# Transformer layer: modulated norms, windowed grouped-query attention, top-2 mixture of experts

A Trainium2 kernel in raw Bass, and a series of changes to it. Each change is traced through the code, then its result is given.

Every engine runs its own program, and Tensor, Scalar, Vector and Pool each walk the same list of slots, in which 64 attention units overlap with normalisation, projections and routing. The table `RING` places the projection, transpose and routing entries in slots; each fills one of two PSUM banks, `ring[n % 2]`, and a query or key is then rotated, split into a high part by Scalar and a low part by Vector, and used by `scores`. Negative slots form a prologue that also splits `wq` and `wo` and fills `gates` from the four `modulation` products. After the slot loop, routed rows pass through the experts in slots of 128 rows, and Pool scatters the results for the final sum. Buffers are reused throughout, and only counted semaphores and each engine's program order keep reads and writes apart.

## The inputs

The reference program's inputs, by name, type and shape:

~~~text
L0_attn_x: float32 [2, 1024, 256]
L0_attn_Wq: float32 [256, 2048]
L0_attn_bq: float32 [2048]
L0_attn_Wk: float32 [256, 512]
L0_attn_bk: float32 [512]
L0_attn_Wv: float32 [256, 512]
L0_attn_bv: float32 [512]
L0_attn_Wo: float32 [2048, 256]
L0_attn_bo: float32 [256]
L0_ffn_w_gate: float32 [256, 8]
L0_ffn_w1: float32 [8, 256, 512]
L0_ffn_w3: float32 [8, 256, 512]
L0_ffn_w2: float32 [8, 512, 256]
L0_c: float32 [2, 256]
L0_wmod: float32 [256, 1536]
~~~

## The kernel

This version passes the check below. Parts that the changes do not touch are left out, as marked.

~~~python
import math
from contextlib import ExitStack
import numpy as np
import concourse.bass as bass
from concourse import mybir
from concourse.alu_op_type import AluOpType as ALU
B, S, E = 2, 1024, 256
NQ, NKV, HD = 16, 4, 128
HG = NQ // NKV
WINDOW = 64
NX, TOPK, INNER = 8, 2, 512
SOFTCAP, EPS = 30.0, 1e-5
P = 128
EC = E // P
TILES = S // P
ALL = B * TILES
TOKENS = B * S
HALF = TILES // 2
W_SCALE = 64.0
P_SCALE = 64.0
K_SCALE = 1.0 / math.sqrt(HD)
MASKED = -1e30
REGION = TOKENS + P
ROWS = NX * REGION + P
UNUSED_ROW = NX * REGION
SLOTS = 40
ROW = 2 * E + 2
SKIP = TOPK * TOKENS
HALVES = ALL // HALF
PER_HALF = NKV * HALF
UNITS = HALVES * PER_HALF
FIRST_SLOT, LAST_SLOT = -10, (HALVES - 1) * PER_HALF + 33
Q_AHEAD = 6
def ring_entries():
    at = {}
    for i, pair in enumerate([[("ln", 0, 0), ("ln", 0, 1)], [], [("k", 0, 0), ("v", 0, 0)],
                              [("v", 0, 1), ("v", 0, 2)], [("v", 0, 3), ("q", 0, 0)], [("q", 1, 0), ("q", 2, 0)],
                              [("q", 3, 0), ("q", 4, 0)], [("q", 5, 0)]]):
        at[FIRST_SLOT + 1 + i] = pair
    for k in range(UNITS - Q_AHEAD):
        at[k] = [("q", k + Q_AHEAD, 0)]
    for j, k in enumerate((1, 2, 7)):
        at[k].append(("k", 0, j + 1))
    for H in range(1, HALVES):
        first = PER_HALF * H
        for kind, slots in (("ln", (-17, -16)), ("v", (-13, -12, -11, -10)), ("k", (-7, -5, -4, -3))):
            for j, d in enumerate(slots):
                at.setdefault(first + d, []).append((kind, H, j))
    for H in range(HALVES):
        for d, e in ((23, ("lt", H, 0)), (24, ("lt", H, 1)), (26, ("lg", H, 0)), (30, ("rk", H, 0))):
            at.setdefault(PER_HALF * H + d, []).append(e)
    return at
RING = ring_entries()
assert max(map(len, RING.values())) <= 2
ORDER = [e for k in sorted(RING) for e in RING[k]]
ENTRIES = len(ORDER)
NTH = {e: n for n, e in enumerate(ORDER)}
VAL_AT = {e: n for n, e in enumerate(e for e in ORDER if e[0] == "v")}
ROPED = [e for e in ORDER if e[0] in "qk"]
SPLIT = [e for e in ORDER if e[0] in ("q", "k", "ln")]
NSPLIT = len(SPLIT)
ON_POOL = [e for k in sorted(RING) for e in RING[k] if e[0] in "qk" and k >= 0 and (e[0] == "k" or len(RING[k]) == 1)]
ON_VECTOR = [e for e in ROPED if e not in ON_POOL]
NZ, NA = 3, 4
NORMS = sorted([(FIRST_SLOT, "in", 0)] + [(PER_HALF * H - (19 if H == 1 else 22), "in", H) for H in range(1, HALVES)]
               + [(PER_HALF * H + 20, "out", H) for H in range(HALVES)])
NORM_AT = {slot: n for n, (slot, _, _) in enumerate(NORMS)}
X_ORDER = [0, 1, 2, 3, 4, 5, 6, 8, 10, 11, 12, 7, 9] + list(range(13, 3 * NX))
SPLIT_X = {59: [0], 60: [1], 61: [2], 62: [3], 63: [4], 64: [5, 6], 65: [7, 8], 66: [9, 10], 68: [11],
           69: [12, 13, 14], 73: [15, 16, 17]}
LATE_X = 18
assert sorted(X_ORDER) == list(range(3 * NX)) and sum(SPLIT_X.values(), []) == list(range(LATE_X))
ROPE_IN = 16 * 5
SMALL_IN = 16 * 11
POOL_READY = 7
def layer_kernel(nc, x, wq, bq, wk, bk, wv, bv, wo, bo, w_gate, w1, w3, w2, c_t, wmod,
# ... lines 77 to 79 left out
    ACT = mybir.ActivationFunctionType
    X = mybir.AxisListType.X
    routed = nc.dram_tensor("routed", [ROWS, ROW], f16).ap()
    results = nc.dram_tensor("results", [TOPK * TOKENS, E], f32).ap()
    with ExitStack() as ctx:
        def sb(name, shape, dt):
            return ctx.enter_context(nc.sbuf_tensor(name, shape, dt))
        def sem(name):
            return ctx.enter_context(nc.semaphore(name))
        PER_X = 6 * 1024
        region = sb("region", [P, NX * PER_X], f16)
        taken = [0]
        def carve(cols):
            at = taken[0]
            taken[0] += cols
            assert taken[0] <= NX * PER_X
            return region[:, at:at + cols]
# ... lines 97 to 100 left out
        KEYS = WINDOW + S
# ... lines 102 to 147 left out
        G = [P, HALF, NX]
# ... lines 149 to 171 left out
        NST = 8
        def xst(n):
            return (stage, xstage, arot_stage, q_stage)[n % NST // 2][:, n % 2, :]
# ... lines 175 to 189 left out
        PAIRS = ALL // 2
        pair = region[:, 0:PAIRS * TOPK * 2 * E * 2].bitcast(f32).rearrange(
            "p (a k t n) -> p a k t n", a=PAIRS, k=TOPK, t=2)
        def bank(name):
            return ctx.enter_context(nc.psum_tensor(name, [P, 512], f32))
# ... lines 195 to 297 left out
        def slot_list():
            return range(FIRST_SLOT, LAST_SLOT + 1)
        def norm_in(H):
            return xn if H == 0 else stage[:, 0, :].rearrange("p (t n) -> p t n", t=HALF)
        def tail_at(k, d):
            return next((H for H in range(HALVES) if k == PER_HALF * H + d), None)
        SPLIT_AT = {e: n for n, e in enumerate(SPLIT)}
        ROPED_AT = {e: n for n, e in enumerate(ROPED)}
        def rotated(e):
            return (s_rotated_pool, ON_POOL.index(e) + 1) if e in ON_POOL else (s_rotated, ON_VECTOR.index(e) + 1)
        def bias_of(e):
            kind, i, j = e
            return (i % PER_HALF) // HALF * HG + i % HG if kind == "q" else NQ + j
        def dest(e, s):
            kind, i, j = e
            src = arot[:, SPLIT_AT[e] % NA, :]
            if kind == "q":
                return (q_s[:, i // 4 % 2, s, :, i % 4, :], src.rearrange("p (t q) -> p t q", q=64))
            if kind == "k":
                return keys[:, j, s, WINDOW + 512 * (i % 2):WINDOW + 512 * (i % 2 + 1)], src
            return hT[:, s, j, 512 * (i % 2):512 * (i % 2 + 1)], src
        @block.sync
        def _(sp):
# ... lines 321 to 323 left out
            wmod_v = wmod.rearrange("(c p) n -> p c n", p=P)
            sp.dma_start(wmod_s[:, :, 0:512], wmod_v[:, :, 0:512]).then_inc(s_cols_in, 16)
            sp.dma_start(ident_f[:, :], ident).then_inc(s_ident_in, 16)
            sp.dma_start(wk_f, wk.rearrange("(c p) n -> p c n", p=P)).then_inc(s_wkv_in[0], 16)
# ... lines 328 to 331 left out
            sp.dma_start(wq_f, wq.rearrange("(c p) n -> p c n", p=P)).then_inc(s_wq_in, 16)
            sp.dma_start(wmod_s[:, :, 512:1536], wmod_v[:, :, 512:1536]).then_inc(s_wmod_in, 16)
            for dst, src in ((masks[:, :, :].bitcast(u16), mask_t), (ident_h[:, :], ident16),
                             (ident_b[:, :].bitcast(u16), identb),
# ... lines 336 to 344 left out
            for i in range(4):
                if i >= 2:
                    sp.wait_ge(s_wo_lo, i - 1)
                sp.dma_start(stage[:, i % 2, :].rearrange("p (h n) -> p h n", h=4),
                             wo[4 * i * HD:4 * (i + 1) * HD, :].rearrange("(h p) n -> p h n", p=P)
# ... lines 350 to 361 left out
            def load_expert(n):
# ... lines 363 to 370 left out
                src = ((w1, w3)[w][e].rearrange("(c p) n -> p c n", p=P) if w < 2
                       else w2[e].rearrange("(c p) n -> p c n", p=P))
                sp.dma_start(xst(n).rearrange("p (c n) -> p c n", c=EC if w < 2 else INNER // P),
                             src).then_inc(s_stage_in[n % NST], 16)
            for n in range(3 * NX):
# ... lines 376 to 378 left out
            for e in range(NX):
                row = nc.sync.value_load(counts_i[0:1, e:e + 1], min_val=0, max_val=ROWS - P)
                sp.dma_start(routed[bass.ds(row, P), :], pad[:, :]).then_inc(s_pads_written, 16)
            sp.wait_ge(s_routed_rows, HALVES * TOPK * HALF * 16)
            sp.wait_ge(s_pads_written, 16 * (NX + 1))
            sp.wait_ge(s_slots_ready, 1)
            sp.wait_ge(s_expert_lo, 3 * NX - 2)
            def load_slot(i, a, first):
                row = nc.sync.value_load(slot_ri[0:1, bass.ds(i * 4 + a, 1)] if not isinstance(i, int)
                                         else slot_ri[0:1, a:a + 1], min_val=0, max_val=ROWS - P)
                if not first:
                    sp.wait_ge(s_y_written[a % 2], (i * 2 + a // 2 - 1) * 16)
                sp.dma_start(x_rows[:, a, :], routed[bass.ds(row, P), :]).then_inc(s_slot_in[a], 16)
            for a in range(4):
                load_slot(0, a, True)
            with sp.Fori(1, SLOTS // 4) as i:
                for a in range(4):
                    load_slot(i, a, False)
            for a in range(2):
                sp.wait_ge(s_y_written[a], SLOTS // 2 * 16)
            res_v = results.rearrange("(k t p) n -> p k t n", k=TOPK, p=P)
            out_v = out.rearrange("(t p) n -> p t n", p=P)
            for n in range(PAIRS):
                for k in range(TOPK):
                    sp.dma_start(pair[:, n, k, :, :], res_v[:, k, 2 * n:2 * n + 2, :]).then_inc(s_pair_in[n], 16)
            for n in range(PAIRS):
                sp.wait_ge(s_summed_up, n + 1)
                sp.dma_start(out_v[:, 2 * n:2 * n + 2, :], x_s[:, 2 * n:2 * n + 2, :]).then_inc(s_out_written, 16)
            sp.wait_ge(s_out_written, 16 * PAIRS)
        @block.tensor
        def _(pe):
            mm = nc.tensor.matmul
            def three(out_ap, lhs, rhs, first, last):
                mm(out_ap, lhs(0), rhs(0), start=first, stop=False)
                mm(out_ap, lhs(0), rhs(1), start=False, stop=False)
                return mm(out_ap, lhs(1), rhs(0), start=False, stop=last)
            pe.wait_ge(s_cols_in, 16)
            pe.wait_ge(s_silu_done, 1)
            for v in range(4):
                for c in range(EC):
                    last = mm(score[0][:, B * v:B * (v + 1)], wmod_s[:, c, v * P:(v + 1) * P], silu_c[:, c, :],
                              start=(c == 0), stop=(c == EC - 1))
            last.then_inc(s_mod_cols, 1)
            def modulation(i):
                if i == 0:
                    pe.wait_ge(s_wmod_in, 16)
                    pe.wait_ge(s_wide_done, 1)
                for c in range(EC):
                    last = mm((t_ps, o_ps, y_ps[0], y_ps[1])[i][:, :], wide_c[:, c, i // 2, :],
                              wmod_s[:, c, 512 * (i % 2 + 1):512 * (i % 2 + 2)], start=(c == 0), stop=(c == EC - 1))
                last.then_inc(s_mod_wide, 1)
            def entry(e):
                kind, i, j = e
                n = NTH[e]
                bank = ring[n % 2]
                if n >= 2:
                    pe.wait_ge(s_ring_freed, n - 1)
                if kind == "ln":
                    if i == 0:
                        pe.wait_ge(s_ident_in, 16)
                    pe.wait_ge(s_normed, i + 1)
                    for t in range(HALF):
                        last = nc.tensor.transpose(bank[:, t * P:(t + 1) * P], norm_in(i)[:, t, j * P:(j + 1) * P],
                                                   ident_f[:, :])
                elif kind in "kq":
                    half = i if kind == "k" else i // PER_HALF
                    cols = slice(half % 2 * 512, (half % 2 + 1) * 512)
                    if kind == "k":
                        w, at = wk_s, j * HD
                        if e == ("k", 0, 0):
                            pe.wait_ge(s_wkv_lo, 1)
                    else:
                        w, at = wq_s, bias_of(e) * HD
                        if i == 0:
                            pe.wait_ge(s_wq_lo, 2 * EC)
                    pe.wait_ge(s_split_lo, SPLIT_AT[("ln", half, 1)] + 1)
                    for c in range(EC):
                        last = three(bank[:, :], lambda s: w[:, s, c, at:at + HD],
                                     lambda s: hT[:, s, c, cols], c == 0, c == EC - 1)
                elif kind == "v":
                    at = (i % 2 * HALF + j) * P
                    rows = slice(at, at + P)
                    if e == ("v", 0, 0):
                        pe.wait_ge(s_wkv_lo, 2)
                    pe.wait_ge(s_split_lo, SPLIT_AT[("ln", i, 1)] + 1)
                    for c in range(EC):
                        last = three(bank[:, :], lambda s: hT[:, s, c, rows], lambda s: wv_s[:, s, c, :],
                                     c == 0, c == EC - 1)
                elif kind == "lt":
                    pe.wait_ge(s_h2_done, i + 1)
                    for t in range(2):
                        for c in range(EC):
                            last = nc.tensor.transpose(bank[:, (2 * t + c) * P:(2 * t + c + 1) * P],
                                                       xn[:, 2 * j + t, c * P:(c + 1) * P], ident_f[:, :])
                elif kind == "lg":
                    pe.wait_ge(s_ring_freed, NTH[("lt", i, 1)] + 1)
                    for t in range(HALF):
                        for c in range(EC):
                            at = (2 * (t % 2) + c) * P
                            last = mm(bank[:, t * NX:(t + 1) * NX], h2T[:, t // 2, at:at + P], wg_s[:, c, :],
                                      start=(c == 0), stop=(c == EC - 1))
                else:
                    pe.wait_ge(s_shifted_s, i + 1)
                    width = (HALF + 1) * NX
                    mm(bank[:, 0:width], lower_h[:, :], chosen[:, :, :].rearrange("p t n -> p (t n)"),
                       start=True, stop=False)
                    for t in range(HALF):
                        m = HALF - t
                        last = mm(bank[:, (t + 1) * NX:width].rearrange("p (t n) -> p t n", n=NX), ones_h[:, :],
                                  chosen[:, t:t + 1, :].to_broadcast([P, m, NX]), start=False, stop=(m == 1))
                last.then_inc(s_ring_filled, 1)
            def where(k):
                h = k // PER_HALF
                return h, k // HALF % NKV, HALF * (h % 2) + k % HALF
            def scores(k):
                h, g, t = where(k)
                if k >= 2:
                    pe.wait_ge(s_exped, k - 1)
                if k == 0:
                    pe.wait_ge(s_small_in, SMALL_IN)
                    pe.wait_ge(s_pool_ready, POOL_READY)
                if k % 4 == 0:
                    need = max(SPLIT_AT[("q", k + 3, 0)], SPLIT_AT[("k", h, g)])
                    pe.wait_ge(s_split_lo, need + 1)
                bank = score[k % 2]
                mm(bank[:, :], ident_b[:, :], masks[:, 1 if t == 0 else 0, :], start=True, stop=False)
                for blk in range(2):
                    for hp in range(2):
                        cols = bank[:, (2 * blk + hp) * P:(2 * blk + hp + 1) * P]
                        def kk(s):
                            if blk:
                                at = WINDOW + t * P
                                return keys[:, g, s, at:at + P]
                            v = keys[:, g, s, 0:P]
                            return bass.AP(v.tensor, v.offset + WINDOW + t * P,
                                           [list(v.ap[0]), [-WINDOW, 2], [1, WINDOW]])
                        def qq(s):
                            return q_s[:, k // 4 % 2, s, 2 * (t % HALF) + blk, 2 * hp:2 * hp + 2, :].rearrange(
                                "p h q -> p (h q)")
                        mm(cols, qq(0), kk(0), start=False, stop=False)
                        mm(cols, qq(0), kk(1), start=False, stop=False)
                        last = mm(cols, qq(1), kk(0), start=False, stop=(blk == 1 and hp == 1))
                last.then_inc(s_scored, 1)
            def transposed(k):
                pe.wait_ge(s_normalized, k + 1)
                if k == 0:
                    pe.wait_ge(s_wide_taken, 4)
                if k >= 1:
                    pe.wait_ge(s_pT_lo, k)
                for j in range(4):
                    last = nc.tensor.transpose(t_ps[:, j * P:(j + 1) * P], probs[:, k % 2, j, :], ident_f[:, :])
                last.then_inc(s_probs_t, 1)
# ... lines 531 to 545 left out
            def project(k):
                h, g, t = where(k)
                u = k % 4
                pe.wait_ge(s_att_lo, k + 1)
                if h >= 1 and g == 0 and u % 2 == 0:
                    pe.wait_ge(s_y_taken, 2 * h - 1 + u // 2)
                if k == 0:
                    pe.wait_ge(s_wo_lo, 4)
                cols = y_ps[u // 2][:, (u % 2) * E:(u % 2 + 1) * E]
                for n in range(HG):
                    for i, (sa, sw) in enumerate(((0, 0), (0, 1), (1, 0))):
                        last = mm(cols, att[:, k % 2, sa, n, :], wo_s[:, sw, g * HG + n, :],
                                  start=(g == 0 and n == 0 and i == 0 and u % 2 == 0),
                                  stop=(g == 3 and n == 3 and i == 2), skip_group_check=True)
                last.then_inc(s_projected, 1)
            for k in slot_list():
                if 0 <= k < UNITS:
                    scores(k)
                for e in RING.get(k, ()):
                    entry(e)
                if -7 <= k < -3:
                    modulation(k + 7)
                if 0 <= k - 1 < UNITS:
                    transposed(k - 1)
                if 0 <= k - 2 < UNITS:
                    attend(k - 2)
                if 0 <= k - 3 < UNITS:
                    project(k - 3)
            pe.wait_ge(s_expert_lo, 3 * NX)
            pe.wait_ge(s_slots_ready, 1)
            x_ps, it_ps, d_ps = ring[0], t_ps, o_ps
            x_ps_h = x_ps[:, :].bitcast(f16)
            def rows_t(s, i, a, first):
# ... lines 579 to 585 left out
            def up(s, a, early):
# ... lines 587 to 591 left out
                for w, (bank, done) in enumerate(((score[a % 2], s_up_ps), (y_ps[a % 2], s_gate_ps))):
# ... lines 593 to 596 left out
                    last.then_inc(done, 1)
            def inner_t(s, a, first):
                pe.wait_ge(s_inner_done, s + 1)
                if not first:
                    pe.wait_ge(s_innerT_lo, s)
                for q in range(4):
                    last = nc.tensor.transpose(it_ps[:, q * P:(q + 1) * P], inner[:, a % 2, q * P:(q + 1) * P],
                                               ident_f[:, :])
                last.then_inc(s_innerT_ps, 1)
            def down(s, a, first):
                e = nc.tensor.value_load(slot_xi[0:1, bass.ds(s, 1)] if not isinstance(s, int)
                                         else slot_xi[0:1, s:s + 1], min_val=0, max_val=NX - 1)
                pe.wait_ge(s_innerT_lo, s + 1)
                if not first:
                    pe.wait_ge(s_y_out, s)
                for c in range(INNER // P):
                    last = three(d_ps[:, 0:E], lambda q: innerT[:, a % 2, q, c * P:(c + 1) * P],
                                 lambda q: region[:, bass.ds(e * PER_X + 4 * 1024 + q * 1024 + c * E, E)],
                                 c == 0, c == INNER // P - 1)
                last.then_inc(s_down_ps, 1)
            def slot(i, a, head):
                s = i * 4 + a
                rows_t(s, i, a, head and a == 0)
                if not head or a >= 2:
                    down(s - 2, a - 2, head and a == 2)
                if not head or a >= 1:
                    inner_t(s - 1, a - 1, head and a == 1)
                up(s, a, head and a < 2)
            for a in range(4):
                slot(0, a, True)
            with pe.Fori(1, SLOTS // 4) as i:
                for a in range(4):
                    slot(i, a, False)
            down(SLOTS - 2, 0, False)
            inner_t(SLOTS - 1, 1, False)
            down(SLOTS - 1, 1, False)
        @block.scalar
        def _(act):
            A = nc.scalar.activation
            act.wait_ge(s_c_in, 16)
            A(silu_c[:, :, :], c_s[:, :, :], ACT.Silu).then_inc(s_silu_done, 1)
            def split_wkv(i):
                act.wait_ge(s_wkv_in[i], 16)
                A((wk_s, wv_s)[i][:, 0], (wk_f, wv_f)[i], ACT.Copy, scale=(W_SCALE * K_SCALE, W_SCALE)[i]
                  ).then_inc(s_wkv_hi, 1)
            def split_wq(c):
                if c == 0:
                    act.wait_ge(s_wq_in, 16)
                for n in range(2):
                    A(wq_s[:, 0, c, n * 1024:(n + 1) * 1024], wq_f[:, c, n * 1024:(n + 1) * 1024],
                      ACT.Copy, scale=W_SCALE).then_inc(s_wq_hi, 1)
            def split_wo(i):
                act.wait_ge(s_wo_in[i % 2], 16 * (i // 2 + 1))
                A(wo_s[:, 0, 4 * i:4 * (i + 1), :], stage[:, i % 2, :].rearrange("p (h n) -> p h n", h=4),
                  ACT.Copy, scale=W_SCALE).then_inc(s_wo_hi, 1)
            split_wkv(0)
            split_wkv(1)
            act.wait_ge(s_scaled_bias, 1)
            def split_expert(n):
# ... lines 656 to 665 left out
                at = m // 3 * PER_X + m % 3 * 2048
                A(region[:, at:at + 1024], xst(n), ACT.Copy, scale=W_SCALE).then_inc(s_expert_hi, 1)
            def swap(e):
                r, n = ROPED_AT[e], NTH[e]
# ... lines 670 to 678 left out
            for k in slot_list():
                if 0 <= k - 2 < UNITS:
                    u = k - 2
                    act.wait_ge(s_probs_t, u + 1)
                    if u >= 2:
                        act.wait_ge(s_att_ps, u - 1)
                    A(pT[:, u % 2, 0, :], t_ps[:, :], ACT.Copy, scale=P_SCALE).then_inc(s_pT_hi, 1)
                if 0 <= k - 3 < UNITS:
                    u = k - 3
# ... lines 688 to 701 left out
                for e in RING.get(k, ()):
                    if e[0] in "qk":
                        swap(e)
                    elif e[0] == "v":
                        act.wait_ge(s_ring_filled, NTH[e] + 1)
                        if e[1] >= 2:
                            act.wait_ge(s_att_ps, PER_HALF * (e[1] - 1))
                            if e[1] % 2 == 0 and e[2] == 3:
                                act.wait_ge(s_att_ps, PER_HALF * (e[1] - 1) + 1)
                        A(vals[:, 0, e[1] % 2 * HALF + e[2], :], ring[NTH[e] % 2][:, :], ACT.Copy,
                          scale=1 / W_SCALE).then_inc(s_val_hi, 1)
                for e in RING.get(k - 1, ()):
                    if e in SPLIT_AT:
                        if e[0] == "ln":
                            act.wait_ge(s_ring_freed, NTH[e] + 1)
                        else:
                            turned_sum, value = rotated(e)
                            act.wait_ge(turned_sum, value)
                        if e == ("q", 0, 0):
                            act.wait_ge(s_mod_wide, 4)
                        if e[0] == "q" and e[1] >= 8:
                            act.wait_ge(s_scored, e[1] // 4 * 4 - 4)
                        if e[0] == "k" and e[1] >= 2:
                            last_use = (PER_HALF * (e[1] - 1) + HALF * e[2] if e[1] % 2 == 0
                                        else PER_HALF * (e[1] - 2) + HALF * e[2] + 3)
                            act.wait_ge(s_scored, last_use + 1)
                        dst, src = dest(e, 0)
                        A(dst, src, ACT.Copy).then_inc(s_split_hi, 1)
                if k in (-8, -7):
                    split_wq(k + 8)
                if -6 <= k < -2:
                    split_wo(k + 6)
                if -7 <= k < -3:
                    bb, v = divmod(k + 7, 2)
                    act.wait_ge(s_mod_wide, k + 8)
                    A(gates[:, 2 * v:2 * v + 2, bb, :],
                      (t_ps, o_ps, y_ps[0], y_ps[1])[k + 7][:, :].rearrange("p (v n) -> p v n", v=2),
                      ACT.Copy).then_inc(s_wide_taken, 1)
                h = tail_at(k, 23)
                if h is not None:
                    act.wait_ge(s_h2_done, h + 1)
                    if h:
                        act.wait_ge(s_routed_rows, h * 128)
                    A(pay[:, :, 0:E], xn[:, :, :], ACT.Copy).then_inc(s_pay_hi, 1)
                h = tail_at(k, 27)
                if h is not None:
                    act.wait_ge(s_ring_freed, NTH[("lg", h, 0)] + 1)
# ... lines 749 to 755 left out
            for n in range(LATE_X, 3 * NX):
                split_expert(n)
            def inner_hi(s, a, early):
                act.wait_ge(s_innerT_ps, s + 1)
                if not early:
                    act.wait_ge(s_down_ps, s - 1)
                A(innerT[:, a % 2, 0, :], t_ps[:, :], ACT.Copy).then_inc(s_innerT_hi, 1)
            def result(s, half, a, early):
                act.wait_ge(s_down_ps, s + 1)
                if not early:
                    act.wait_ge(s_y_written[a % 2], half * 16)
                A(y_s[:, a % 2, :], o_ps[:, 0:E], ACT.Copy, scale=1 / W_SCALE).then_inc(s_y_out, 1)
            def slot(i, a, head):
                s = i * 4 + a
                if not head or a >= 1:
                    inner_hi(s - 1, a - 1, head and a < 3)
                if not head or a >= 2:
                    result(s - 2, i * 2 + a // 2 - 1, a - 2, head)
                act.wait_ge(s_up_ps, s + 1)
                if not head or a >= 2:
                    act.wait_ge(s_inner_done, s - 1)
                A(silu_g[:, a % 2, :], score[a % 2][:, :], ACT.Silu, scale=1 / W_SCALE
                  ).then_inc(s_silu_g_done, 1)
            for a in range(4):
                slot(0, a, True)
            with act.Fori(1, SLOTS // 4) as i:
                for a in range(4):
                    slot(i, a, False)
            result(SLOTS - 2, SLOTS // 2 - 1, 0, False)
            inner_hi(SLOTS - 1, 1, False)
            result(SLOTS - 1, SLOTS // 2 - 1, 1, False)
            for n in range(PAIRS):
                act.wait_ge(s_pair_in[n], 32)
                for t in range(2):
                    last = A(pair[:, n, 0, t, :], pair[:, n, 0, t, :], ACT.Copy,
                             scale=weight[:, 0, 2 * n + t:2 * n + t + 1])
                last.then_inc(s_first_done, 1)
        @block.vector
        def _(dve):
            V = nc.vector
            done = [0]
            def link(ins):
                done[0] += 1
                ins.then_inc(s_vector_step, 1)
                dve.wait_ge(s_vector_step, done[0])
            S_ = V.scalar_tensor_tensor
            dve.wait_ge(s_silu_done, 1)
            for c in range(EC):
                last = V.tensor_copy(wide_c[:, c], silu_c[:, c, :].unsqueeze(2).to_broadcast([P, B, P]))
            last.then_inc(s_wide_done, 1)
            def modulation_and_biases():
                dve.wait_ge(s_mod_cols, 1)
# ... lines 808 to 816 left out
            def split_wk():
                dve.wait_ge(s_wkv_hi, 1)
                S_(wk_s[:, 1], wk_f, W_SCALE * K_SCALE, wk_s[:, 0], ALU.mult, ALU.subtract).then_inc(s_wkv_lo, 1)
            def split_wv():
                dve.wait_ge(s_wkv_hi, 2)
                S_(wv_s[:, 1], wv_f, W_SCALE, wv_s[:, 0], ALU.mult, ALU.subtract).then_inc(s_wkv_lo, 1)
            def split_wq(c):
                for n in range(2):
                    dve.wait_ge(s_wq_hi, 2 * c + n + 1)
                    S_(wq_s[:, 1, c, n * 1024:(n + 1) * 1024], wq_f[:, c, n * 1024:(n + 1) * 1024], W_SCALE,
                       wq_s[:, 0, c, n * 1024:(n + 1) * 1024], ALU.mult, ALU.subtract).then_inc(s_wq_lo, 1)
            def split_wo(i):
                dve.wait_ge(s_wo_hi, i + 1)
                S_(wo_s[:, 1, 4 * i:4 * (i + 1), :], stage[:, i % 2, :].rearrange("p (h n) -> p h n", h=4), W_SCALE,
                   wo_s[:, 0, 4 * i:4 * (i + 1), :], ALU.mult, ALU.subtract).then_inc(s_wo_lo, 1)
            def form_gates(i):
                gv = gates_flat[:, (0, 3)[i // 4 % 2], :]
# ... lines 834 to 849 left out
            def split_expert(n):
                dve.wait_ge(s_expert_hi, n + 1)
                at = X_ORDER[n] // 3 * PER_X + X_ORDER[n] % 3 * 2048
                S_(region[:, at + 1024:at + 2048], xst(n), W_SCALE, region[:, at:at + 1024],
                   ALU.mult, ALU.subtract).then_inc(s_expert_lo, 1)
            def xt(t, n=1):
                return x_flat[:, t * E:(t + n) * E]
            def statistics(n):
                _, which, H = NORMS[n]
                if which == "in":
                    dve.wait_ge(s_x_in[H], 16)
                else:
                    dve.wait_ge(s_y_done, 2 * H + 2)
                for i in range(HALF):
                    last = V.bn_stats(stats[:, i, :], xt(HALF * H + i))
                link(last)
                for i in range(HALF):
                    last = V.bn_aggr(mean_var[:, i, :], stats[:, i, :])
                link(last)
                V.tensor_scalar(var_eps[:, :], mean_var[:, :, 1], EPS, None, ALU.add).then_inc(s_variance, 1)
            def normalize(n):
                _, which, H = NORMS[n]
                dve.wait_ge(s_rstd_done, n + 1)
                if which == "in":
                    if H == 1:
                        dve.wait_ge(s_wo_lo, 3)
                    for i in range(HALF):
                        last = V.tensor_scalar(norm_in(H)[:, i, :], xt(HALF * H + i), mean_var[:, i, 0:1],
                                               rstd[:, i:i + 1], ALU.subtract, ALU.mult)
                    last.then_inc(s_normed, 1)
                else:
                    for i in range(HALF):
                        last = S_(xn[:, i, :], xt(HALF * H + i), mean_var[:, i, 0:1], gates[:, 2, H // 2, :],
                                  ALU.subtract, ALU.mult)
                    last.then_inc(s_scaled, 1)
            def modulate(H):
                dve.wait_ge(s_scaled, H + 1)
                for i in range(HALF):
                    last = S_(xn[:, i, :], xn[:, i, :], rstd[:, i:i + 1], gates[:, 1, H // 2, :], ALU.mult, ALU.add)
                last.then_inc(s_h2_done, 1)
            def take(e):
# ... lines 891 to 922 left out
            def rotate(e):
                r, a = ROPED_AT[e], arot[:, SPLIT_AT[e] % NA, :]
                dve.wait_ge(s_turned, r + 1)
                dve.wait_ge(s_ring_freed, NTH[e] + 1)
                V.tensor_tensor(a, a, zrot[:, r % NZ, :], ALU.add).then_inc(s_rotated, 1)
            def low(e):
                dve.wait_ge(s_split_hi, SPLIT_AT[e] + 1)
                (hi, src), (lo, _) = dest(e, 0), dest(e, 1)
                V.tensor_tensor(lo, src, hi, ALU.subtract).then_inc(s_split_lo, 1)
            def residual(h, q):
                dve.wait_ge(s_projected, PER_HALF * h + 12 + 2 * q + 2)
                dve.wait_ge(s_residual, HALF * h + 2 * q + 2)
                ga2 = gates[:, 0, h // 2, :].unsqueeze(1).to_broadcast([P, 2, E])
# ... lines 936 to 950 left out
            def gate_choice(h):
                dve.wait_ge(s_capped_s, h + 1)
                pick(one1, capped[:, :, :])
                V.tensor_tensor(shifted[:, :, :], capped[:, :, :], best[:, :].unsqueeze(2).to_broadcast(G),
                                ALU.subtract)
                link(S_(tmp[:, :, :], one1[:, :, :], -4.0, capped[:, :, :], ALU.mult, ALU.add))
            def second_choice(h):
                pick(one2, tmp[:, :, :])
                V.tensor_tensor(chosen[:, 0:HALF, :], one1[:, :, :], one2[:, :, :], ALU.add
                                ).then_inc(s_shifted_s, 1)
# ... lines 961 to 979 left out
            def row_max(k):
                if 0 <= k < UNITS:
                    dve.wait_ge(s_scored, k + 1)
                    V.tensor_reduce(neg_max[:, k % 2, :], score[k % 2][:, :].rearrange("p (j n) -> p j n", j=4),
                                    X, ALU.max, negate=True).then_inc(s_maxed, 1)
            for k in slot_list():
# ... lines 986 to 1008 left out
                if not hurry:
                    for e in RING.get(k - 1, ()):
                        take(e)
                if 0 <= k < UNITS:
                    dve.wait_ge(s_exped, k + 1)
                    V.reciprocal(inv_sum[:, k % 2, :], row_sum[:, k % 2, :]).then_inc(s_summed, 1)
                for e in RING.get(k - 1, ()):
                    if e in ON_VECTOR:
                        rotate(e)
                for e in RING.get(k - 2, ()):
                    if e in SPLIT_AT:
                        low(e)
                if k == -8:
                    split_wv()
                if k in (-7, -6):
                    split_wq(k + 7)
                if -5 <= k < -1:
                    split_wo(k + 5)
                if k == FIRST_SLOT:
                    statistics(0)
                    normalize(0)
                elif k in NORM_AT:
                    statistics(NORM_AT[k])
                elif k - 1 in NORM_AT and k - 1 != FIRST_SLOT:
                    normalize(NORM_AT[k - 1])
                if -2 <= k < 3:
                    if k == -2:
                        dve.wait_ge(s_wide_taken, 4)
                        dve.wait_ge(s_small_in, SMALL_IN)
                    form_gates(2 * k + 4)
# ... lines 1039 to 1069 left out
            SG = [P, SLOTS, NX]
# ... lines 1071 to 1083 left out
            V.tensor_copy(slot_xi[:, :], slot_x[:, :])
            V.tensor_copy(slot_ri[:, :], slot_row[:, :]).then_inc(s_slots_ready, 1)
            for n in range(LATE_X, 3 * NX):
                split_expert(n)
            x_ps_h = ring[0][:, :].bitcast(f16)
            def inner_lo(s, a):
                dve.wait_ge(s_innerT_hi, s + 1)
                V.tensor_tensor(innerT[:, a % 2, 1, :], t_ps[:, :], innerT[:, a % 2, 0, :], ALU.subtract
                                ).then_inc(s_innerT_lo, 1)
            def slot(i, a, head):
                s = i * 4 + a
                dve.wait_ge(s_xT_ps, s + 1)
                if not head or a >= 2:
                    dve.wait_ge(s_gate_ps, s - 1)
                V.tensor_copy(xT[:, a % 2, :], x_ps_h[:, 0:512]).then_inc(s_xT_done, 1)
                if not head or a >= 1:
                    inner_lo(s - 1, a - 1)
                dve.wait_ge(s_silu_g_done, s + 1)
                dve.wait_ge(s_gate_ps, s + 1)
                if not head or a >= 2:
                    dve.wait_ge(s_innerT_ps, s - 1)
                S_(inner[:, a % 2, :], y_ps[a % 2][:, :], 1 / W_SCALE, silu_g[:, a % 2, :], ALU.mult, ALU.mult
                   ).then_inc(s_inner_done, 1)
            for a in range(4):
                slot(0, a, True)
            with dve.Fori(1, SLOTS // 4) as i:
                for a in range(4):
                    slot(i, a, False)
            inner_lo(SLOTS - 1, 1)
            for n in range(PAIRS):
                dve.wait_ge(s_first_done, n + 1)
                for t in range(2):
                    last = S_(pair[:, n, 1, t, :], pair[:, n, 1, t, :],
                              weight[:, 1, 2 * n + t:2 * n + t + 1], pair[:, n, 0, t, :], ALU.mult, ALU.add)
                link(last)
                V.tensor_tensor(pair[:, n, 0], pair[:, n, 1],
                                gates[:, 3, 2 * n // TILES, :].unsqueeze(1).to_broadcast([P, 2, E]), ALU.mult
                                ).then_inc(s_mixed, 1)
        @block.gpsimd
        def _(pool):
            Q = nc.gpsimd
# ... lines 1125 to 1131 left out
            def rsqrt(n):
                pool.wait_ge(s_variance, n + 1)
                Q.tensor_tensor(rstd[:, :], var_eps[:, :], power[:, :], ALU.pow).then_inc(s_rstd_done, 1)
# ... lines 1135 to 1147 left out
            for k in slot_list():
# ... lines 1149 to 1154 left out
                if 0 <= k < UNITS:
# ... lines 1156 to 1158 left out
                    Q.tensor_tensor(probs[:, k % 2], exps[:, k % 2],
                                    inv_sum[:, k % 2, :].unsqueeze(2).to_broadcast([P, 4, P]), ALU.mult
                                    ).then_inc(s_normalized, 1)
                for e in RING.get(k, ()):
                    if e in ROPED_AT:
                        r = ROPED_AT[e]
                        half = (e[1] if e[0] == "k" else e[1] // PER_HALF) % 2
                        z = zrot[:, r % NZ, :]
                        pool.wait_ge(s_swapped, r + 1)
                        Q.tensor_tensor(z, z, sin_s[:, half * 512:(half + 1) * 512], ALU.mult
                                        ).then_inc(s_turned, 1)
                if k == -5:
                    pool.wait_ge(s_wq_lo, 2 * EC)
                    Q.memset(valx[:, :, 0, :], 0.0).then_inc(s_pool_ready, 1)
                if k in NORM_AT:
                    rsqrt(NORM_AT[k])
                if 4 <= k % (2 * PER_HALF) < 4 + TILES and 0 <= k < UNITS:
                    b = k // (2 * PER_HALF)
                    t = b * TILES + k % (2 * PER_HALF) - 4
                    if t == b * TILES:
                        pool.wait_ge(s_gates_ready, 1)
                        pool.wait_ge(s_normed, 2 * b + 2)
                    Q.tensor_tensor(x_s[:, t, :], x_s[:, t, :], ga_bo[:, b, :], ALU.add).then_inc(s_residual, 1)
                if k == PER_HALF * (HALVES - 1) + 26:
                    pool.wait_ge(s_pay_lo, HALVES)
                    Q.tensor_copy(pay_again[:, :, 0:2 * E], pay[:, :, 0:2 * E])
                for d, c, tiles in ((32, 0, (0, 1)), (33, 0, (2, 3)), (35, 1, (0, 1)), (36, 1, (2, 3))):
# ... lines 1186 to 1194 left out
            def scatter(s, a):
                pool.wait_ge(s_y_out, s + 1)
                Q.indirect_dma_start(results,
                                     bass.IndirectOffsetOnAxis(ap=x_rows[:, a, 2 * E:ROW].bitcast(u32), axis=0),
                                     y_s[:, a % 2, :], None, bounds_check=TOPK * TOKENS - 1, oob_is_err=False
                                     ).then_inc(s_y_written[s % 2], 16)
            for s in range(SLOTS):
                scatter(s, s % 4)
            for n in range(PAIRS):
                pool.wait_ge(s_mixed, n + 1)
                x2 = x_s[:, 2 * n:2 * n + 2, :]
                Q.tensor_tensor(x2, x2, pair[:, n, 0], ALU.add).then_inc(s_summed_up, 1)
def _pairs_last(a, heads):
    n = a.shape[-1]
    return a.reshape(a.shape[:-1] + (heads, HD // 2, 2)).swapaxes(-1, -2).reshape(a.shape[:-1] + (n,))
def _constants():
# ... lines 1211 to 1221 left out
    tile = lambda e, o: np.tile(np.hstack([e, e, o, o]), (2, 1))
# ... lines 1223 to 1231 left out
def kernel(**inputs):
# ... lines 1233 to 1247 left out
    for name, v in given.items():
        v = np.ascontiguousarray(v)
        arrays[f"in_{name}"] = v
        args[name] = nc.dram_tensor(f"in_{name}", v.shape, _mybir.dt.from_np(v.dtype), kind="ExternalInput").ap()
    out = nc.dram_tensor("out", (TOKENS, E), _mybir.dt.float32, kind="ExternalOutput").ap()
# ... lines 1253 to 1256 left out
~~~

## The check

Each version is built for the chip and then run in the instruction-level simulator with its race detector on. The run must end, and the outputs must be finite and agree with the reference within bounds. A version can fail by a data race (a PSUM bank conflict among them), a semaphore race, a deadlock, NaN or inf, wrong values, a read of memory that it has not written, or a refusal by the build. The simulator fills memory that was never written with NaN and refuses most reads of bytes that still belong to an earlier tile.

## Change 1, to the kernel above

~~~diff
--- before.py
+++ after.py
@@ -29,7 +29,7 @@
 HALVES = ALL // HALF
 PER_HALF = NKV * HALF
 UNITS = HALVES * PER_HALF
-FIRST_SLOT, LAST_SLOT = -10, (HALVES - 1) * PER_HALF + 33
+FIRST_SLOT, LAST_SLOT = -9, (HALVES - 1) * PER_HALF + 33
 Q_AHEAD = 6
 def ring_entries():
     at = {}
@@ -59,7 +59,7 @@
 ROPED = [e for e in ORDER if e[0] in "qk"]
 SPLIT = [e for e in ORDER if e[0] in ("q", "k", "ln")]
 NSPLIT = len(SPLIT)
-ON_POOL = [e for k in sorted(RING) for e in RING[k] if e[0] in "qk" and k >= 0 and (e[0] == "k" or len(RING[k]) == 1)]
+ON_POOL = [e for k in sorted(RING) for e in RING[k] if e[0] in "qk" and (k >= 0 or e[1] % 2 == 0) and (k < 0 or e[0] == "k" or len(RING[k]) == 1)]
 ON_VECTOR = [e for e in ROPED if e not in ON_POOL]
 NZ, NA = 3, 4
 NORMS = sorted([(FIRST_SLOT, "in", 0)] + [(PER_HALF * H - (19 if H == 1 else 22), "in", H) for H in range(1, HALVES)]
@@ -563,8 +563,8 @@
                     scores(k)
                 for e in RING.get(k, ()):
                     entry(e)
-                if -7 <= k < -3:
-                    modulation(k + 7)
+                if -6 <= k < -2:
+                    modulation(k + 6)
                 if 0 <= k - 1 < UNITS:
                     transposed(k - 1)
                 if 0 <= k - 2 < UNITS:
@@ -727,15 +727,15 @@
                             act.wait_ge(s_scored, last_use + 1)
                         dst, src = dest(e, 0)
                         A(dst, src, ACT.Copy).then_inc(s_split_hi, 1)
-                if k in (-8, -7):
-                    split_wq(k + 8)
+                if k in (-7, -6):
+                    split_wq(k + 7)
+                if -5 <= k < -1:
+                    split_wo(k + 5)
                 if -6 <= k < -2:
-                    split_wo(k + 6)
-                if -7 <= k < -3:
-                    bb, v = divmod(k + 7, 2)
-                    act.wait_ge(s_mod_wide, k + 8)
+                    bb, v = divmod(k + 6, 2)
+                    act.wait_ge(s_mod_wide, k + 7)
                     A(gates[:, 2 * v:2 * v + 2, bb, :],
-                      (t_ps, o_ps, y_ps[0], y_ps[1])[k + 7][:, :].rearrange("p (v n) -> p v n", v=2),
+                      (t_ps, o_ps, y_ps[0], y_ps[1])[k + 6][:, :].rearrange("p (v n) -> p v n", v=2),
                       ACT.Copy).then_inc(s_wide_taken, 1)
                 h = tail_at(k, 23)
                 if h is not None:
@@ -1018,12 +1018,12 @@
                 for e in RING.get(k - 2, ()):
                     if e in SPLIT_AT:
                         low(e)
-                if k == -8:
+                if k == -7:
                     split_wv()
-                if k in (-7, -6):
-                    split_wq(k + 7)
-                if -5 <= k < -1:
-                    split_wo(k + 5)
+                if k in (-6, -5):
+                    split_wq(k + 6)
+                if -4 <= k < 0:
+                    split_wo(k + 4)
                 if k == FIRST_SLOT:
                     statistics(0)
                     normalize(0)
@@ -1167,7 +1167,7 @@
                         pool.wait_ge(s_swapped, r + 1)
                         Q.tensor_tensor(z, z, sin_s[:, half * 512:(half + 1) * 512], ALU.mult
                                         ).then_inc(s_turned, 1)
-                if k == -5:
+                if k == -4:
                     pool.wait_ge(s_wq_lo, 2 * EC)
                     Q.memset(valx[:, :, 0, :], 0.0).then_inc(s_pool_ready, 1)
                 if k in NORM_AT:
~~~

The prologue starts at slot -9, with its ring entries, modulation and weight splits one slot later, and `ON_POOL` gains the even-indexed entries of negative slots. Two things are to be checked: whether each prologue entry in `ON_POOL` is rotated once and counted in `s_rotated_pool` order, and whether `low` for `("q", 3, 0)` raises `s_split_lo` for `scores(0)` before Vector waits on `s_exped`.

For negative slots the new filter keeps even indices: `("k", 0, 0)`, `("q", 0, 0)`, `("q", 2, 0)` and `("q", 4, 0)`. They head `ON_POOL` in slot order, so `rotated` returns counts 1 to 4 of `s_rotated_pool`. `ON_VECTOR` is the complement, so Vector's `if e in ON_VECTOR` passes them by. No entry is in both lists.

With `FIRST_SLOT` at -9, `("q", 3, 0)` lies in slot -2. Vector calls `low` for `RING.get(k - 2, ())`, hence in slot 0. There `dve.wait_ge(s_exped, k + 1)`, asking for 1, is printed above that loop. Through slot -1 Vector has run `low` for two `ln` entries, `("k", 0, 0)` and queries 0 to 2, so `s_split_lo` stands at 6.

`scores(0)` needs `SPLIT_AT[("q", 3, 0)] + 1`, which is 7, and raises `s_scored` only after its matmuls. `row_max(0)` waits for `s_scored` 1 before it raises `s_maxed`, and the exponential that `s_exped` counts needs that maximum. Tensor waits for Vector's seventh `low`, Vector for Scalar's exponential, Scalar for the maximum, and the maximum for Tensor. The circle is closed.

Verdict: it deadlocks.

Result: the version deadlocked.

~~~text
DeadlockException: Deadlock detected!
simulate(): machine quiescent with 46 timeline(s) still parked — deadlock:
  core 0 I-5439: parked on DeviceAcquire { device: Engine { engine: Activation, component: WAIT_STAGE }, role: OTHER, parts: DeviceParts { mask: 65535, mode: 0 } }
  core 0 I-5439: parked on SemWait { wait: SyncWait { sync_type: semaphore, id: 137, ant_name: Some("maxed"), wait_mode: sem_ge_imm, wait_value: Some(1), wait_reg: None }, receive_overhead_ns: 8 }
  core 0 I-5440: parked on DeviceAcquire { device: Engine { engine: Activation, component: WAIT_STAGE }, role: OTHER, parts: DeviceParts { mask: 65535, mode: 0 } }
  core 0 I-5441: parked on DeviceAcquire { device: Engine { engine: Activation, component: WAIT_STAGE }, role: OTHER, parts: DeviceParts { mask: 65535, mode: 0 } }
[cut]
~~~

## Change 2, to the kernel above

~~~diff
--- before.py
+++ after.py
@@ -29,18 +29,17 @@
 HALVES = ALL // HALF
 PER_HALF = NKV * HALF
 UNITS = HALVES * PER_HALF
-FIRST_SLOT, LAST_SLOT = -10, (HALVES - 1) * PER_HALF + 33
+FIRST_SLOT, LAST_SLOT = -11, (HALVES - 1) * PER_HALF + 33
 Q_AHEAD = 6
 def ring_entries():
     at = {}
-    for i, pair in enumerate([[("ln", 0, 0), ("ln", 0, 1)], [], [("k", 0, 0), ("v", 0, 0)],
-                              [("v", 0, 1), ("v", 0, 2)], [("v", 0, 3), ("q", 0, 0)], [("q", 1, 0), ("q", 2, 0)],
-                              [("q", 3, 0), ("q", 4, 0)], [("q", 5, 0)]]):
-        at[FIRST_SLOT + 1 + i] = pair
+    for i, pair in enumerate([[("ln", 0, 0), ("ln", 0, 1)]]
+                             + [[("k", 0, 2 * i), ("k", 0, 2 * i + 1)] for i in range(2)]
+                             + [[("v", 0, 2 * i), ("v", 0, 2 * i + 1)] for i in range(2)]
+                             + [[("q", 2 * i, 0), ("q", 2 * i + 1, 0)] for i in range(3)]):
+        at[i - 9 if i else -10] = pair
     for k in range(UNITS - Q_AHEAD):
         at[k] = [("q", k + Q_AHEAD, 0)]
-    for j, k in enumerate((1, 2, 7)):
-        at[k].append(("k", 0, j + 1))
     for H in range(1, HALVES):
         first = PER_HALF * H
         for kind, slots in (("ln", (-17, -16)), ("v", (-13, -12, -11, -10)), ("k", (-7, -5, -4, -3))):
@@ -419,14 +418,16 @@
                     last = mm(score[0][:, B * v:B * (v + 1)], wmod_s[:, c, v * P:(v + 1) * P], silu_c[:, c, :],
                               start=(c == 0), stop=(c == EC - 1))
             last.then_inc(s_mod_cols, 1)
-            def modulation(i):
-                if i == 0:
-                    pe.wait_ge(s_wmod_in, 16)
-                    pe.wait_ge(s_wide_done, 1)
-                for c in range(EC):
-                    last = mm((t_ps, o_ps, y_ps[0], y_ps[1])[i][:, :], wide_c[:, c, i // 2, :],
-                              wmod_s[:, c, 512 * (i % 2 + 1):512 * (i % 2 + 2)], start=(c == 0), stop=(c == EC - 1))
-                last.then_inc(s_mod_wide, 1)
+            def modulation():
+                pe.wait_ge(s_wmod_in, 16)
+                pe.wait_ge(s_wide_done, 1)
+                for bb in range(B):
+                    for half in range(2):
+                        for c in range(EC):
+                            last = mm((t_ps, o_ps, y_ps[0], y_ps[1])[2 * bb + half][:, :], wide_c[:, c, bb, :],
+                                      wmod_s[:, c, 512 * (half + 1):512 * (half + 2)],
+                                      start=(c == 0), stop=(c == EC - 1))
+                        last.then_inc(s_mod_wide, 1)
             def entry(e):
                 kind, i, j = e
                 n = NTH[e]
@@ -559,12 +560,12 @@
                                   stop=(g == 3 and n == 3 and i == 2), skip_group_check=True)
                 last.then_inc(s_projected, 1)
             for k in slot_list():
+                if k == -5:
+                    modulation()
                 if 0 <= k < UNITS:
                     scores(k)
                 for e in RING.get(k, ()):
                     entry(e)
-                if -7 <= k < -3:
-                    modulation(k + 7)
                 if 0 <= k - 1 < UNITS:
                     transposed(k - 1)
                 if 0 <= k - 2 < UNITS:
@@ -717,8 +718,6 @@
                         else:
                             turned_sum, value = rotated(e)
                             act.wait_ge(turned_sum, value)
-                        if e == ("q", 0, 0):
-                            act.wait_ge(s_mod_wide, 4)
                         if e[0] == "q" and e[1] >= 8:
                             act.wait_ge(s_scored, e[1] // 4 * 4 - 4)
                         if e[0] == "k" and e[1] >= 2:
@@ -871,8 +870,6 @@
                 _, which, H = NORMS[n]
                 dve.wait_ge(s_rstd_done, n + 1)
                 if which == "in":
-                    if H == 1:
-                        dve.wait_ge(s_wo_lo, 3)
                     for i in range(HALF):
                         last = V.tensor_scalar(norm_in(H)[:, i, :], xt(HALF * H + i), mean_var[:, i, 0:1],
                                                rstd[:, i:i + 1], ALU.subtract, ALU.mult)
@@ -1018,12 +1015,12 @@
                 for e in RING.get(k - 2, ()):
                     if e in SPLIT_AT:
                         low(e)
-                if k == -8:
+                if k == -9:
                     split_wv()
-                if k in (-7, -6):
-                    split_wq(k + 7)
-                if -5 <= k < -1:
-                    split_wo(k + 5)
+                if k in (-8, -7):
+                    split_wq(k + 8)
+                if -6 <= k < -2:
+                    split_wo(k + 6)
                 if k == FIRST_SLOT:
                     statistics(0)
                     normalize(0)
@@ -1167,7 +1164,7 @@
                         pool.wait_ge(s_swapped, r + 1)
                         Q.tensor_tensor(z, z, sin_s[:, half * 512:(half + 1) * 512], ALU.mult
                                         ).then_inc(s_turned, 1)
-                if k == -5:
+                if k == -6:
                     pool.wait_ge(s_wq_lo, 2 * EC)
                     Q.memset(valx[:, :, 0, :], 0.0).then_inc(s_pool_ready, 1)
                 if k in NORM_AT:
~~~

The prologue starts at slot -11 with all first-half keys ahead of values and queries, issues all modulation at slot -5, and drops two waits, on `s_mod_wide` and `s_wo_lo`. Two things are to be checked: whether Tensor reaches `modulation()` without needing Scalar work behind its slot -7 `s_mod_wide` wait, and whether program order and remaining semaphores order `wmod_s` and `stage` reads before any overwrite.

Scalar's slot -7 copy waits for `s_mod_wide` 1, and Tensor calls `modulation()` at the head of slot -5. The last entry ahead of it is number 7, `("v", 0, 1)`, which waits for `s_ring_freed` 6, the release of `("k", 0, 3)`. Vector takes that key in slot -6. To get there it needs `s_wq_hi` 4 from `split_wq(1)` and the key swaps; in Scalar's slot -7 both stand above the copy. `s_wmod_in` and `s_wide_done` come from outside the slot loop, so the wait is met.

`("q", 0, 0)` now lies in slot -4 and is split in Scalar slot -3. The copies of slots -7 to -4 have by then waited for counts 1 to 4, and the Trainium skill's page "TensorE: Matmul & The Clock Gate" says matmuls complete in program order, so all `wmod_s` reads are over. `low` waits for that split. `normalize` for half 1 writes `stage[:, 0, :]` in Vector slot -2. Vector's `split_wo(2)` read it in slot -4, behind Scalar's read by `s_wo_hi` 3; slot -3's `link` waits and the `s_variance` to `s_rstd_done` exchange lie between.

Verdict: it passes the check.

Result: the version passed the check.

## Change 3, to the kernel above

~~~diff
--- before.py
+++ after.py
@@ -23,7 +23,7 @@
 REGION = TOKENS + P
 ROWS = NX * REGION + P
 UNUSED_ROW = NX * REGION
-SLOTS = 40
+SLOTS = TOPK * TOKENS // P + NX - 1
 ROW = 2 * E + 2
 SKIP = TOPK * TOKENS
 HALVES = ALL // HALF
@@ -59,7 +59,7 @@
 ROPED = [e for e in ORDER if e[0] in "qk"]
 SPLIT = [e for e in ORDER if e[0] in ("q", "k", "ln")]
 NSPLIT = len(SPLIT)
-ON_POOL = [e for k in sorted(RING) for e in RING[k] if e[0] in "qk" and k >= 0 and (e[0] == "k" or len(RING[k]) == 1)]
+ON_POOL = [e for k in sorted(RING) for e in RING[k] if e[0] in "qk" and (k >= 0 or e[1] % 2 == 0) and (k < 0 or e[0] == "k" or len(RING[k]) == 1)]
 ON_VECTOR = [e for e in ROPED if e not in ON_POOL]
 NZ, NA = 3, 4
 NORMS = sorted([(FIRST_SLOT, "in", 0)] + [(PER_HALF * H - (19 if H == 1 else 22), "in", H) for H in range(1, HALVES)]
@@ -385,7 +385,7 @@
             sp.wait_ge(s_expert_lo, 3 * NX - 2)
             def load_slot(i, a, first):
                 row = nc.sync.value_load(slot_ri[0:1, bass.ds(i * 4 + a, 1)] if not isinstance(i, int)
-                                         else slot_ri[0:1, a:a + 1], min_val=0, max_val=ROWS - P)
+                                         else slot_ri[0:1, i * 4 + a:i * 4 + a + 1], min_val=0, max_val=ROWS - P)
                 if not first:
                     sp.wait_ge(s_y_written[a % 2], (i * 2 + a // 2 - 1) * 16)
                 sp.dma_start(x_rows[:, a, :], routed[bass.ds(row, P), :]).then_inc(s_slot_in[a], 16)
@@ -394,8 +394,10 @@
             with sp.Fori(1, SLOTS // 4) as i:
                 for a in range(4):
                     load_slot(i, a, False)
+            for a in range(SLOTS % 4):
+                load_slot(SLOTS // 4, a, False)
             for a in range(2):
-                sp.wait_ge(s_y_written[a], SLOTS // 2 * 16)
+                sp.wait_ge(s_y_written[a], (SLOTS + 1 - a) // 2 * 16)
             res_v = results.rearrange("(k t p) n -> p k t n", k=TOPK, p=P)
             out_v = out.rearrange("(t p) n -> p t n", p=P)
             for n in range(PAIRS):
@@ -627,9 +629,11 @@
             with pe.Fori(1, SLOTS // 4) as i:
                 for a in range(4):
                     slot(i, a, False)
-            down(SLOTS - 2, 0, False)
-            inner_t(SLOTS - 1, 1, False)
-            down(SLOTS - 1, 1, False)
+            for a in range(SLOTS % 4):
+                slot(SLOTS // 4, a, False)
+            down(SLOTS - 2, SLOTS - 2, False)
+            inner_t(SLOTS - 1, SLOTS - 1, False)
+            down(SLOTS - 1, SLOTS - 1, False)
         @block.scalar
         def _(act):
             A = nc.scalar.activation
@@ -781,9 +785,11 @@
             with act.Fori(1, SLOTS // 4) as i:
                 for a in range(4):
                     slot(i, a, False)
-            result(SLOTS - 2, SLOTS // 2 - 1, 0, False)
-            inner_hi(SLOTS - 1, 1, False)
-            result(SLOTS - 1, SLOTS // 2 - 1, 1, False)
+            for a in range(SLOTS % 4):
+                slot(SLOTS // 4, a, False)
+            result(SLOTS - 2, (SLOTS - 2) // 2, SLOTS - 2, False)
+            inner_hi(SLOTS - 1, SLOTS - 1, False)
+            result(SLOTS - 1, (SLOTS - 1) // 2, SLOTS - 1, False)
             for n in range(PAIRS):
                 act.wait_ge(s_pair_in[n], 32)
                 for t in range(2):
@@ -1109,7 +1115,9 @@
             with dve.Fori(1, SLOTS // 4) as i:
                 for a in range(4):
                     slot(i, a, False)
-            inner_lo(SLOTS - 1, 1)
+            for a in range(SLOTS % 4):
+                slot(SLOTS // 4, a, False)
+            inner_lo(SLOTS - 1, SLOTS - 1)
             for n in range(PAIRS):
                 dve.wait_ge(s_first_done, n + 1)
                 for t in range(2):
~~~

`SLOTS` becomes 39, with the three leftover slots unrolled after each four-slot loop, and `ON_POOL` gains the even-indexed entries of negative slots. Two things are to be checked: whether the unrolled tail uses the slot indices, buffer parities and `s_y_written` counts that continue the loop's sequence, and whether each added `ON_POOL` entry is rotated once, with its `s_rotated_pool` count matching what `rotated` returns.

`SLOTS` is 32 + 7 = 39, and eight experts sharing 4096 rows fill at most 39 slots of 128. The loops cover slots 4 to 35; the tail calls use `i` = 9 and `a` = 0 to 2, and `load_slot` reads `slot_ri` at `i * 4 + a`, 36 to 38. Since 36 is even, `a % 2` stays the slot's parity; the closing calls pass 37 and 38 themselves. Loads 36, 37 and 38 wait for 17, 17 and 18 scatters, which end with slots 32, 33 and 34, the former users of their `x_rows`. `result` for slots 34 to 38 waits for 17, 17, 18, 18 and 19, each ending two slots earlier, the former user of that `y_s` half. The final counts, 20 even and 19 odd, match Pool's `range(SLOTS)`.

`ON_POOL` gains `("k", 0, 0)` and queries 0, 2 and 4, at counts 1 to 4; `("k", 0, 1)` becomes 5. `ON_VECTOR` is the complement, so Vector rotates none of them, and both lists follow slot order, from which `rotated` counts. Pool's slot -5 wait for `s_wq_lo` 4 is served by Vector slot -6, which needs `s_wq_hi` 4 from Scalar slot -7.

Verdict: it passes the check.

Result: the version passed the check.

## Change 4, to the kernel above

~~~diff
--- before.py
+++ after.py
@@ -727,15 +727,15 @@
                             act.wait_ge(s_scored, last_use + 1)
                         dst, src = dest(e, 0)
                         A(dst, src, ACT.Copy).then_inc(s_split_hi, 1)
-                if k in (-8, -7):
-                    split_wq(k + 8)
-                if -6 <= k < -2:
-                    split_wo(k + 6)
-                if -7 <= k < -3:
-                    bb, v = divmod(k + 7, 2)
-                    act.wait_ge(s_mod_wide, k + 8)
+                if k in (-7, -6):
+                    split_wq(k + 7)
+                if -5 <= k < -1:
+                    split_wo(k + 5)
+                if -5 <= k < -1:
+                    bb, v = divmod(k + 5, 2)
+                    act.wait_ge(s_mod_wide, k + 6)
                     A(gates[:, 2 * v:2 * v + 2, bb, :],
-                      (t_ps, o_ps, y_ps[0], y_ps[1])[k + 7][:, :].rearrange("p (v n) -> p v n", v=2),
+                      (t_ps, o_ps, y_ps[0], y_ps[1])[k + 5][:, :].rearrange("p (v n) -> p v n", v=2),
                       ACT.Copy).then_inc(s_wide_taken, 1)
                 h = tail_at(k, 23)
                 if h is not None:
~~~

On the Scalar engine `split_wq` and `split_wo` move one slot later and the `gates` copies two slots later, while the other engines keep their slots. Two things are to be checked: whether Vector's same-slot waits on `s_wq_hi` and `s_wo_hi` close no cycle with Scalar's waits, and whether the fourth `gates` copy at slot -2 needs nothing that Vector issues after its `s_wide_taken` wait.

Vector's `split_wq` stays in slots -7 and -6 and its `split_wo` in slots -5 to -2, the very slots in which Scalar now issues the high parts. Inside a Vector slot the takes, `rotate` and `low` stand above these calls. Above Scalar's split in the same slot stand swaps, value copies and the splits of `RING.get(k - 1, ())`. What those need is above Vector's wait: in slot -6, `s_ring_freed` 3 and 4 for Tensor's two value entries and `s_rotated` 1 for `("k", 0, 0)`; in slot -4, the rotation of `("q", 0, 0)`. That split's `s_mod_wide` 4 comes from Tensor slot -4. Loads 2 and 3, used in Scalar slots -3 and -2, need `s_wo_lo` 1 and 2 from Vector slots -5 and -4. No cycle forms.

Scalar's fourth copy in slot -2 uses index `k + 5` = 3 and waits for count 4, already reached. Above it stand the swap of `("q", 5, 0)`, the splits of queries 3 and 4, and `split_wo(3)`. Vector's slot -2 takes and rotations feed the swap and the query splits and precede its `s_wide_taken` wait, which stands at the form-gates block. `transposed(0)` also waits for 4 before it writes `t_ps`.

Verdict: it passes the check.

Result: the version passed the check.

## Change 5, to the kernel above

~~~diff
--- before.py
+++ after.py
@@ -563,8 +563,6 @@
                     scores(k)
                 for e in RING.get(k, ()):
                     entry(e)
-                if -7 <= k < -3:
-                    modulation(k + 7)
                 if 0 <= k - 1 < UNITS:
                     transposed(k - 1)
                 if 0 <= k - 2 < UNITS:
~~~

The Tensor engine's slot loop no longer calls `modulation`, while its definition and the code that consumes its results stay. Two things are to be checked: whether `t_ps`, `o_ps` and `y_ps` hold the modulation products when Scalar copies them to `gates`, and whether every remaining wait on `s_mod_wide` has enough increments to be met.

`modulation` is the only printed writer of all four banks `t_ps`, `o_ps`, `y_ps[0]` and `y_ps[1]` in the prologue; Tensor's matmuls before the slot loop write `score[0]`. Without the calls the banks hold nothing that Scalar may copy. Each copy, however, stands behind `act.wait_ge(s_mod_wide, k + 8)`, so Scalar comes to that wait before any read of an unwritten bank.

`last.then_inc(s_mod_wide, 1)` stands inside `modulation` alone, so the semaphore stays at 0. Scalar's first copy is in slot -7 and asks for 1. By then Scalar has swapped `("k", 0, 0)`, copied `("v", 0, 0)` and split `wq`; everything later on its queue is held.

The copy of `("v", 0, 1)` belongs to Scalar slot -6, so `s_val_hi` stays at 1 and Vector, taking that entry in slot -5, cannot go on. Four ring entries have been released. Tensor fills entries 4 and 5, whose waits ask for 3 and 4, and then stops at entry 6, `("v", 0, 3)`, which asks for `s_ring_freed` 5. Tensor waits for Vector, Vector for Scalar, and Scalar for a count that no instruction raises.

Verdict: it deadlocks.

Result: the version deadlocked.

~~~text
DeadlockException: Deadlock detected!
simulate(): machine quiescent with 35 timeline(s) still parked — deadlock:
  core 0 I-516: parked on SemWait { wait: SyncWait { sync_type: semaphore, id: 127, ant_name: Some("ring_freed"), wait_mode: sem_ge_imm, wait_value: Some(5), wait_reg: None }, receive_overhead_ns: 12 }
  core 0 I-5372: parked on SemWait { wait: SyncWait { sync_type: semaphore, id: 112, ant_name: Some("mod_wide"), wait_mode: sem_ge_imm, wait_value: Some(1), wait_reg: None }, receive_overhead_ns: 8 }
  core 0 I-5374: parked on DeviceAcquire { device: Engine { engine: Activation, component: WAIT_STAGE }, role: OTHER, parts: DeviceParts { mask: 65535, mode: 0 } }
  core 0 I-5376: parked on DeviceAcquire { device: Engine { engine: Activation, component: WAIT_STAGE }, role: OTHER, parts: DeviceParts { mask: 65535, mode: 0 } }
[cut]
~~~

## Change 6, on top of change 2

~~~diff
--- before.py
+++ after.py
@@ -718,6 +718,8 @@
                         else:
                             turned_sum, value = rotated(e)
                             act.wait_ge(turned_sum, value)
+                        if e == ("q", 0, 0):
+                            act.wait_ge(s_mod_wide, 4)
                         if e[0] == "q" and e[1] >= 8:
                             act.wait_ge(s_scored, e[1] // 4 * 4 - 4)
                         if e[0] == "k" and e[1] >= 2:
@@ -726,16 +728,17 @@
                             act.wait_ge(s_scored, last_use + 1)
                         dst, src = dest(e, 0)
                         A(dst, src, ACT.Copy).then_inc(s_split_hi, 1)
-                if k in (-8, -7):
-                    split_wq(k + 8)
-                if -6 <= k < -2:
-                    split_wo(k + 6)
+                if k in (-9, -8):
+                    split_wq(k + 9)
                 if -7 <= k < -3:
-                    bb, v = divmod(k + 7, 2)
-                    act.wait_ge(s_mod_wide, k + 8)
-                    A(gates[:, 2 * v:2 * v + 2, bb, :],
-                      (t_ps, o_ps, y_ps[0], y_ps[1])[k + 7][:, :].rearrange("p (v n) -> p v n", v=2),
-                      ACT.Copy).then_inc(s_wide_taken, 1)
+                    split_wo(k + 7)
+                if k == -4:
+                    for bb in range(B):
+                        for v in range(2):
+                            act.wait_ge(s_mod_wide, 2 * bb + v + 1)
+                            A(gates[:, 2 * v:2 * v + 2, bb, :],
+                              (t_ps, o_ps, y_ps[0], y_ps[1])[2 * bb + v][:, :].rearrange("p (v n) -> p v n", v=2),
+                              ACT.Copy).then_inc(s_wide_taken, 1)
                 h = tail_at(k, 23)
                 if h is not None:
                     act.wait_ge(s_h2_done, h + 1)
~~~

The Scalar engine regains the `s_mod_wide` wait before splitting `("q", 0, 0)`, runs `split_wq` and `split_wo` one slot earlier, and issues all four `gates` copies at slot -4. Two things are to be checked: whether the earlier `s_wq_in` and `s_wo_in` waits are met without later Scalar work, and whether all four modulation banks stay intact until copied, with `s_wide_taken` reaching 4 for its waiters.

The `wq` load on Sync stands above the `wo` loop, so `s_wq_in` needs no Scalar work. Scalar runs `split_wo(0)` to `split_wo(3)` in slots -7 to -4. Load 2, used in slot -5, waits for `s_wo_lo` 1 from Vector slot -6. That call needs `s_wo_hi` 1 from Scalar slot -7, and the `low` of `("k", 0, 0)` and `("k", 0, 1)` above it needs `s_split_hi` 3 and 4, also from slot -7. Load 3, used in slot -4, waits for `s_wo_lo` 2 from Vector slot -5, which needs `s_wo_hi` 2 and `s_split_hi` 6, both from Scalar slot -6. All suppliers come earlier on Scalar.

Tensor's `modulation()` in slot -5 writes four separate banks and raises `s_mod_wide` once per bank. Scalar's slot -4 copies wait for `2 * bb + v + 1`, 1 to 4, and read bank `2 * bb + v`. The next writer, `transposed(0)` in Tensor slot 1, waits for `s_wide_taken` 4, and `project(0)` follows in slot 3. Four copies raise that count to 4; Vector asks for it in slot -2. The restored wait for `("q", 0, 0)` falls in Scalar slot -3, after count 4 was seen.

Verdict: it passes the check.

Result: the version passed the check.

## Change 7, on top of change 3

~~~diff
--- before.py
+++ after.py
@@ -59,7 +59,7 @@
 ROPED = [e for e in ORDER if e[0] in "qk"]
 SPLIT = [e for e in ORDER if e[0] in ("q", "k", "ln")]
 NSPLIT = len(SPLIT)
-ON_POOL = [e for k in sorted(RING) for e in RING[k] if e[0] in "qk" and (k >= 0 or e[1] % 2 == 0) and (k < 0 or e[0] == "k" or len(RING[k]) == 1)]
+ON_POOL = [e for k in sorted(RING) for e in RING[k] if e[0] in "qk" and k >= 0 and (e[0] == "k" or len(RING[k]) == 1)]
 ON_VECTOR = [e for e in ROPED if e not in ON_POOL]
 NZ, NA = 3, 4
 NORMS = sorted([(FIRST_SLOT, "in", 0)] + [(PER_HALF * H - (19 if H == 1 else 22), "in", H) for H in range(1, HALVES)]
@@ -385,7 +385,7 @@
             sp.wait_ge(s_expert_lo, 3 * NX - 2)
             def load_slot(i, a, first):
                 row = nc.sync.value_load(slot_ri[0:1, bass.ds(i * 4 + a, 1)] if not isinstance(i, int)
-                                         else slot_ri[0:1, i * 4 + a:i * 4 + a + 1], min_val=0, max_val=ROWS - P)
+                                         else slot_ri[0:1, a:a + 1], min_val=0, max_val=ROWS - P)
                 if not first:
                     sp.wait_ge(s_y_written[a % 2], (i * 2 + a // 2 - 1) * 16)
                 sp.dma_start(x_rows[:, a, :], routed[bass.ds(row, P), :]).then_inc(s_slot_in[a], 16)
~~~

`ON_POOL` returns to entries of non-negative slots only, and the integer branch of `load_slot` indexes `slot_ri` by `a` instead of `i * 4 + a`. Two things are to be checked: whether every integer-`i` call of `load_slot`, including those after the loop, reads its own slot's row from `slot_ri`, and whether `ON_VECTOR` and `ON_POOL` still give each roped entry one rotation and matching count.

Two kinds of call give `load_slot` an integer `i`: `load_slot(0, a, True)` for slots 0 to 3, and the tail `load_slot(SLOTS // 4, a, False)` with `i` = 9 and `a` = 0 to 2, for slots 36 to 38. For the first, `slot_ri[0:1, a:a + 1]` is the slot's own element. For the tail it is element 0, 1 or 2, so `x_rows` receives the rows of slots 0 to 2 a second time.

The rest of the tail keeps the real index: `slot(SLOTS // 4, a, False)` sets `s` = 36 + `a`, and `down` takes its expert from `slot_xi[0:1, s:s + 1]`. Rows of slots 0 to 2 thus meet weights chosen for slots 36 to 38. `scatter` takes its target from `x_rows[:, a, 2 * E:ROW]`, so these products go to the `results` rows of slots 0 to 2, over the right ones, and elements 36 to 38 of `slot_ri` are never read by `load_slot`. All semaphore counts still agree, so nothing stops the run.

The `ON_POOL` filter keeps non-negative slots; `ON_VECTOR`, its complement, regains `("k", 0, 0)` and queries 0, 2 and 4, so that this key and queries 0 to 5 hold counts 1 to 7 in slot order. That place holds; the output is wrong through `slot_ri`.

Verdict: it gives wrong values.

Result: the version gave wrong values.

~~~text
output 0 (2, 1024, 256): relative error 2.995e-02 (under 2e-2 is asked for); farthest at (0, 901, 104): -0.38095617294311523 for -0.9074042439460754
~~~
